# A change to a kernel

A Trainium2 kernel in raw Bass. Each change is traced through the code before it is run; then its result is given, and at the end why.

## The inputs

From the reference program:

~~~python
kernel_name = 'mk_cond_seq_d1_seqx_r2_dfc1d5'
~~~

The reference program's inputs, by name, type and shape:

~~~text
x: float32 [64, 128, 1024]
cond_2048: float32 [64, 1024]
L0_cond_W_ada: float32 [2048, 1024]
L0_cond_b_ada: float32 [2048]
L0_cond_Wq: float32 [1024, 1024]
L0_cond_Wkd: float32 [256, 1024]
L0_cond_Wku: float32 [256, 256]
L0_cond_Wvu: float32 [256, 256]
L0_cond_Wo: float32 [1024, 1024]
~~~

## The kernel

This version passes the check below. Parts that the changes do not touch are left out, as marked.

~~~python
from contextlib import ExitStack
import concourse.bass as bass
from concourse import mybir
ALU = mybir.AluOpType
ACT = mybir.ActivationFunctionType
AX = mybir.AxisListType
F32 = mybir.dt.float32
F32R = mybir.dt.float32r
P = 128
HEAD = 64
HALF = HEAD // 2
KV = 4
# ... lines 13 to 27 stand in the diff
            return ctx.enter_context(nc.sbuf_tensor(name, shape, dt))
        def bank(name):
# ... lines 30 to 78 stand in the diff
        out_stored = sem("out_stored")
# ... lines 80 to 86 stand in the diff
        ckv_done = sem("ckv_done")
        ckvt_done = sem("ckvt_done")
        q_done = sem("q_done")
        kv_done = sem("kv_done")
        kt_done = sem("kt_done")
        qt_done = sem("qt_done")
        s_done = sem("s_done")
        pt_done = sem("pt_done")
        pv_done = sem("pv_done")
        out_done = sem("out_done")
# ... lines 97 to 102 left out
        h_lower = sem("h_lower")
        h_upper = sem("h_upper")
        h_hi = sem("h_hi")
        ht_ready = sem("ht_ready")
        ckv_ready = sem("ckv_ready")
        ckvt_ready = sem("ckvt_ready")
        q_times_table = sem("q_times_table")
        q_ready = sem("q_ready")
        k_times_table = sem("k_times_table")
        k_ready = sem("k_ready")
        kt_ready = sem("kt_ready")
        qt_ready = sem("qt_ready")
        v_ready = sem("v_ready")
        max_ready = sem("max_ready")
        exp_done = sem("exp_done")
        inv_ready = sem("inv_ready")
        probs_ready = sem("probs_ready")
        pt_ready = sem("pt_ready")
# ... lines 121 to 136 stand in the diff
        block = ctx.enter_context(nc.Block())
        @block.sync
        def _(sp):
            def load_x(b):
                if again(b):
                    sp.wait_ge(xt_done, 2 * b)
                sp.dma_start(xs[:, :], x[bass.ds(b, 1), :, :].rearrange("a t c -> (a t) c")
                             ).then_inc(x_loaded, 16)
            def load_chunk(n):
                slot, turn = n % RING, n // RING
                if turn:
                    old = n - RING
                    if old < ADA:
                        sp.wait_ge(ada_done, old + 1)
                    else:
                        sp.wait_ge(lo_split, old - ADA + 1)
                sp.dma_start(ring[:, slot, :], chunk_src(n)).then_inc(chunk_loaded[slot], 16)
            def chunk_src(n):
                if n < KD0:
# ... lines 156 to 166 stand in the diff
                load_chunk(n)
# ... lines 168 to 183 stand in the diff
                    load_x(i + 3)
                for n in range(2):
                    sp.wait_ge(out_added, 2 * i + n + 1)
                    sp.dma_start(out[bass.ds(i, 1), :, n * N2:(n + 1) * N2].rearrange("a t c -> (a t) c"),
                                 res[:, n * N2:(n + 1) * N2]).then_inc(out_stored, 16)
            slot(0, True, True)
            with sp.Fori(1, B - 3) as i:
                slot(i, True, True)
            slot(B - 3, True, True, third=False)
            slot(B - 2, True, False)
            slot(B - 1, False, False)
            sp.wait_ge(out_stored, 32 * B)
        @block.tensor
        def _(pe):
# ... lines 198 to 221 stand in the diff
                        mm = pe.matmul(bank_ap, stationary(s, k), moving(m, k),
                                       start=(k == 0 and (s, m) == PASSES[0]),
                                       stop=(k == n_k - 1 and (s, m) == PASSES[-1]))
                return mm
            def ckv_product(b):
                pe.wait_ge(ht_ready, 2 * b + 2)
                if again(b):
                    pe.wait_ge(v_ready, b)
                split_product(Cb[:, 0:LATENT], lambda s, k: ht[:, s, k, :],
                              lambda m, k: wkd[:, m, k, :], range(KC), KC).then_inc(ckv_done, 1)
            def q_product(b, n, ks):
                if again(b) and 0 in ks:
                    pe.wait_ge(qt_ready, 2 * (b - 1) + n + 1)
                mm = split_product(Q_BANK[n][:, :], lambda s, k: ht[:, s, k, :],
                                   lambda m, k: wq[:, m, k, n * N2:(n + 1) * N2], ks, KC)
                if KC - 1 in ks:
                    mm.then_inc(q_done, 1)
            def ckv_transposes(b):
                pe.wait_ge(ckv_ready, b + 1)
                if again(b):
                    pe.wait_ge(kt_ready, b)
                for k in range(KL):
                    mm = pe.transpose(D[:, k * P:(k + 1) * P], ckv[:, k * P:(k + 1) * P], ident[:, :])
# ... lines 245 to 253 stand in the diff
                    mm = pe.transpose(D[:, p * P:(p + 1) * P], k_nat[:, p * P:(p + 1) * P], ident[:, :])
                mm.then_inc(kt_done, 1)
            def q_transposes(b, n):
                pe.wait_ge(q_ready, 2 * b + n + 1)
                for j in range(4):
                    c = 4 * n + j
# ... lines 260 to 362 stand in the diff
            slot(B - 2, True, False)
            slot(B - 1, False, False)
        @block.scalar
        def _(act):
# ... lines 367 to 441 stand in the diff
            slot(B - 2, True, False)
            slot(B - 1, False, False)
        @block.vector
        def _(dve):
            def row_stats(b):
                dve.wait_ge(x_loaded, 16 * (b + 1))
                for n in range(2):
                    dve.bn_stats(stats[:, n, :], xs[:, n * N2:(n + 1) * N2]).then_inc(half_stats, 1)
            def mean_and_variance(b):
                dve.bn_aggr(mean_var[:, :], stats[:, :, :].rearrange("p a s -> p (a s)")
                            ).then_inc(mean_done, 1)
                dve.wait_ge(mean_done, b + 1)
                dve.tensor_scalar(var_eps[:, :], mean_var[:, 1:2], LN_EPS, None, ALU.add
                                  ).then_inc(var_ready, 1)
            def normalise(b):
# ... lines 457 to 480 stand in the diff
                    dve.wait_ge(q_done, 2 * b)
                for half in range(2):
                    if half == 0:
                        dve.wait_ge(h_lower, b + 1)
                    else:
                        dve.wait_ge(h_upper, b + 1)
                    ks = slice(4 * half, 4 * half + 4)
                    dve.tensor_copy(ht[:, 0, ks, :], h_st[:, ks, :]).then_inc(h_hi, 1)
                for half in range(2):
                    ks = slice(4 * half, 4 * half + 4)
                    dve.wait_ge(h_hi, 2 * b + half + 1)
                    dve.tensor_tensor(ht[:, 1, ks, :], h_st[:, ks, :], ht[:, 0, ks, :].bitcast(F32),
# ... lines 493 to 537 stand in the diff
                dve.tensor_tensor(yt[:, 1, p, :, :], Y_BANK[p][:, :].rearrange("p (j t) -> p j t", t=P),
                                  yt[:, 0, p, :, :].bitcast(F32), ALU.subtract).then_inc(y_ready, 1)
            def add_residual(b, n):
                dve.wait_ge(out_done, 2 * b + n + 1)
                if n == 0:
                    dve.wait_ge(res_loaded, 16 * (b + 1))
                cols = slice(n * N2, (n + 1) * N2)
                dve.tensor_tensor(res[:, cols], Y_BANK[n][:, :], res[:, cols], ALU.add
                                  ).then_inc(out_added, 1)
            row_stats(0)
            dve.wait_ge(half_stats, 2)
# ... lines 549 to 558 stand in the diff
            row_stats(1)
            dve.wait_ge(half_stats, 4)
            mean_and_variance(1)
            for n in range(Q0, O0):
# ... lines 563 to 577 stand in the diff
                if nxt2:
                    row_stats(i + 2)
                    dve.wait_ge(half_stats, 2 * i + 6)
                if nxt:
# ... lines 582 to 604 stand in the diff
            slot(0, True, True)
            with dve.Fori(1, B - 2) as i:
                slot(i, True, True)
            slot(B - 2, True, False)
            slot(B - 1, False, False)
        @block.gpsimd
        def _(pool):
            def inverse_deviation(b):
# ... lines 613 to 632 stand in the diff
                               base=0, pattern=[[-1, P]], channel_multiplier=1).then_inc(ident_ready, 1)
# ... lines 634 to 639 stand in the diff
            add_q(0, 1)
            def slot(i, nxt, nxt2):
                if nxt2:
                    inverse_deviation(i + 2)
                normalise_probs(i, 0)
                normalise_probs(i, 1)
                if nxt:
                    add_q(i + 1, 0)
                    add_k(i + 1)
                normalise_probs(i, 2)
                normalise_probs(i, 3)
                if nxt:
                    add_q(i + 1, 1)
            slot(0, True, True)
            with pool.Fori(1, B - 2) as i:
                slot(i, True, True)
            slot(B - 2, True, False)
            slot(B - 1, False, False)
def rope_tables(tokens):
    import numpy as np
    freqs = (np.float32(1.0) / np.float32(10000.0) ** (np.arange(0, HEAD, 2, dtype=np.float32)
# ... lines 661 to 669 stand in the diff
    from concourse.bass_utils import run_bass_kernel_spmd
    x = np.ascontiguousarray(inputs["x"])
    rows, tokens, width = x.shape
    tiles = width // P
    def by_pairs(w):
        return w.reshape(KV // 2, 2, PER_KV, HEAD, -1).transpose(0, 2, 1, 3, 4).reshape(width, -1)
    w_q = by_pairs(np.asarray(inputs["L0_cond_Wq"])).T
    w_o = by_pairs(np.asarray(inputs["L0_cond_Wo"]).T)
    w_kd = np.asarray(inputs["L0_cond_Wkd"]).T
    w_kv = np.concatenate([np.asarray(inputs["L0_cond_Wku"]).T, np.asarray(inputs["L0_cond_Wvu"]).T], axis=1)
    w_ada = np.asarray(inputs["L0_cond_W_ada"])
    per = width // LATENT
# ... lines 682 to 692 stand in the diff
    arrays = {n: np.ascontiguousarray(a) for n, a in arrays.items()}
    nc = bacc.Bacc("TRN2", target_bir_lowering=False, num_devices=1)
    args = [nc.dram_tensor(n, a.shape, mybir.dt.from_np(a.dtype), kind="ExternalInput").ap()
            for n, a in arrays.items()]
    args.append(nc.dram_tensor("out_y", x.shape, F32, kind="ExternalOutput").ap())
    adaln_gqa_attention(nc, *args)
    return run_bass_kernel_spmd(nc, [arrays], core_ids=[0]).results[0]["out_y"]
~~~

## The check

Each version is built for the chip and then run in the instruction-level simulator with its race detector on. The run must end, and the outputs must be finite and agree with the reference within bounds. A version can fail by a data race, a semaphore race, a deadlock, NaN or inf, wrong values, a read of memory that it has not written, or a refusal by the build. The simulator fills memory that was never written with NaN and refuses most reads of bytes that still belong to an earlier tile.

## Change 1, to the kernel above

~~~diff
--- before.py
+++ after.py
@@ -13,15 +13,17 @@
 PER_KV = 4
 LATENT = 256
 LN_EPS = 1e-5
-RING = 6
+RING = 4
 PASSES = ((0, 0), (0, 1), (1, 0))
+PARTS = 2
 def adaln_gqa_attention(nc: bass.Bass, x, cond_t, w_ada, b_ada, w_q, w_kd, w_kv, w_o, rope, out):
     B, T, C = x.shape
     KC = C // P
     KL = LATENT // P
     N2 = C // 2
     ADA = 2 * KC
-    assert T == P and N2 == 512 and KV * PER_KV * HEAD == C
+    assert T == P and N2 == 512 and KV * PER_KV * HEAD == C and B == HEAD
+    mod_dram = nc.dram_tensor("modulation", [P, B, ADA], F32, kind="Internal").ap()
     ctx = ExitStack()
     with ctx:
         def sb(name, shape, dt=F32):
@@ -30,49 +32,51 @@
             return ctx.enter_context(nc.psum_tensor(name, [P, 512], F32))
         def sem(name):
             return ctx.enter_context(nc.semaphore(name))
-        wq = sb("wq", [P, 2, KC, C], F32R)
-        wo = sb("wo", [P, 2, KC, C], F32R)
-        wkd = sb("wkd", [P, 2, KC, LATENT], F32R)
-        wkv = sb("wkv", [P, KL, 2 * LATENT])
+        wq = sb("wq", [P, PARTS, KC, C], F32R)
+        wo = sb("wo", [P, PARTS, KC, C], F32R)
+        wkd = sb("wkd", [P, PARTS, KC, LATENT], F32R)
+        wkv = sb("wkv", [P, PARTS, KL, 2 * LATENT], F32R)
         ident = sb("ident", [P, P])
-        tables = sb("tables", [P, 4, HEAD])
-        scale1 = sb("scale1", [P, KC, B])
-        shift = sb("shift", [P, KC, B])
-        bias = sb("bias", [P, ADA])
+        tables = sb("tables", [P, 2, HEAD])
         minus_half = sb("minus_half", [P, 1])
         xs = sb("xs", [P, C])
         stats = sb("stats", [P, 2, 6])
         mean_var = sb("mean_var", [P, 2])
         var_eps = sb("var_eps", [P, 1])
         rstd = sb("rstd", [P, 1])
-        ht = sb("ht", [P, 2, KC, P], F32R)
+        mod = sb("mod", [P, ADA])
+        ht = sb("ht", [P, PARTS, KC, P], F32R)
         q_nat = sb("q_nat", [P, C])
         h_st = q_nat[:, :].rearrange("p (k t) -> p k t", t=P)
-        q_rot = sb("q_rot", [P, N2])
-        qt = sb("qt", [P, KC, P])
-        ckv = sb("ckv", [P, LATENT])
-        ckvt = sb("ckvt", [P, KL, P])
+        turned = sb("turned", [P, N2])
+        ckv = turned[:, 0:LATENT]
+        ckvt = sb("ckvt", [P, PARTS, KL, P], F32R)
         k_nat = sb("k_nat", [P, LATENT])
-        k_rot = sb("k_rot", [P, LATENT])
-        kt = sb("kt", [P, 2, P])
+        kt = sb("kt", [P, PARTS, 2, 2 * P], F32R)
         v = sb("v", [P, LATENT])
         neg_max = sb("neg_max", [P, KV * PER_KV])
         sums = sb("sums", [P, KV * PER_KV])
         inv_sums = sb("inv_sums", [P, KV * PER_KV])
-        ring_ctx = ExitStack()
-        ring = ring_ctx.enter_context(nc.sbuf_tensor("ring", [P, RING, C], F32))
-        ring_ctx.close()
-        probs = sb("probs", [P, KV, PER_KV, P])
+        with ExitStack() as early:
+            cond = early.enter_context(nc.sbuf_tensor("cond", [P, KC, B], F32))
+            ada_nat = early.enter_context(nc.sbuf_tensor("ada_nat", [P, 2, N2], F32))
+            bias = early.enter_context(nc.sbuf_tensor("bias", [P, ADA], F32))
+        qt = sb("qt", [P, PARTS, KC, P], F32R)
+        with ExitStack() as early:
+            mod_all = early.enter_context(nc.sbuf_tensor("mod_all", [P, B, ADA], F32))
+        probs = sb("probs", [P, PER_KV, 2, P])
+        with ExitStack() as early:
+            ring = early.enter_context(nc.sbuf_tensor("ring", [P, RING, C], F32))
         pt = sb("pt", [P, 2, PER_KV * P])
-        yt = sb("yt", [P, 2, 2, PER_KV, P], F32R)
+        yt = sb("yt", [P, PARTS, 2, PER_KV, P], F32R)
         res = sb("res", [P, C])
         A, Bk, Cb, D, E, F, G, H = (bank(f"bank_{n}") for n in "abcdefgh")
         Q_BANK = (A, Bk)
         S_BANK = (E, F)
         Y_BANK = (G, H)
-        cond = qt[:, :, 0:B]
         const_loaded = sem("const_loaded")
-        kvw_loaded = sem("kvw_loaded")
+        mod_stored = sem("mod_stored")
+        mod_loaded = sem("mod_loaded")
         chunk_loaded = [sem(f"chunk_loaded{n}") for n in range(RING)]
         x_loaded = sem("x_loaded")
         res_loaded = sem("res_loaded")
@@ -80,7 +84,14 @@
         ident_zero = sem("ident_zero")
         ident_ready = sem("ident_ready")
         ada_done = sem("ada_done")
-        ada_read = sem("ada_read")
+        ada_copied = sem("ada_copied")
+        ada_turned = sem("ada_turned")
+        mod_biased = sem("mod_biased")
+        mod_ready = sem("mod_ready")
+        kt_zeroed = sem("kt_zeroed")
+        ckvt_hi = sem("ckvt_hi")
+        kt_hi = sem("kt_hi")
+        qt_hi = sem("qt_hi")
         hi_split = sem("hi_split")
         lo_split = sem("lo_split")
         xt_done = sem("xt_done")
@@ -121,16 +132,21 @@
         y_hi = sem("y_hi")
         y_ready = sem("y_ready")
         out_added = sem("out_added")
-        N_KD, N_Q, N_O = KC * LATENT // C, KC, KC
-        KD0, Q0, O0 = ADA, ADA + N_KD, ADA + N_KD + N_Q
+        N_KD, N_Q, N_KVW, N_O = KC * LATENT // C, KC, 1, KC
+        KD0, Q0 = ADA, ADA + N_KD
+        KVW0 = Q0 + N_Q
+        O0 = KVW0 + N_KVW
         CHUNKS = O0 + N_O
+        SPLIT_ALL = CHUNKS - ADA
         def split_of(n):
             if n < Q0:
                 per = C // LATENT
                 k = (n - KD0) * per
                 return lambda part: wkd[:, part, k:k + per, :].rearrange("p k n -> p (k n)")
+            if n < KVW0:
+                return lambda part: wq[:, part, n - Q0, :]
             if n < O0:
-                return lambda part: wq[:, part, n - Q0, :]
+                return lambda part: wkv[:, part, :, :].rearrange("p k n -> p (k n)")
             return lambda part: wo[:, part, n - O0, :]
         def again(b):
             return not (isinstance(b, int) and b == 0)
@@ -156,11 +172,13 @@
                     return w_ada[n, :, :]
                 if n < Q0:
                     return w_kd[n - KD0, :, :]
+                if n < KVW0:
+                    return w_q[n - Q0, :, :]
                 if n < O0:
-                    return w_q[n - Q0, :, :]
+                    return w_kv
                 return w_o[n - O0, :, :]
             load_x(0)
-            sp.dma_start(cond, cond_t).then_inc(const_loaded, 16)
+            sp.dma_start(cond[:, :, :], cond_t).then_inc(const_loaded, 16)
             sp.dma_start(bias[:, :], b_ada).then_inc(const_loaded, 16)
             sp.dma_start(tables[:, :, :], rope).then_inc(const_loaded, 16)
             for n in range(KD0):
@@ -168,16 +186,26 @@
             load_x(1)
             for n in range(KD0, O0):
                 load_chunk(n)
-            sp.dma_start(wkv[:, :, :], w_kv).then_inc(kvw_loaded, 16)
-            for n in range(O0, CHUNKS):
+            sp.wait_ge(mod_ready, 2)
+            sp.dma_start(mod_dram, mod_all[:, :, :]).then_inc(mod_stored, 16)
+            for n in range(O0, O0 + RING):
                 load_chunk(n)
             load_x(2)
+            for n in range(O0 + RING, CHUNKS):
+                load_chunk(n)
+            sp.wait_ge(mod_stored, 16)
+            def load_mod(b):
+                sp.wait_ge(h_lower, b)
+                sp.wait_ge(h_upper, b)
+                sp.dma_start(mod[:, :], mod_dram[:, bass.ds(b, 1), :].rearrange("p a m -> p (a m)")
+                             ).then_inc(mod_loaded, 16)
             def slot(i, nxt, nxt2, third=True):
+                if nxt2:
+                    load_mod(i + 2)
                 if again(i):
                     sp.wait_ge(out_stored, 32 * i)
                 else:
-                    sp.wait_ge(lo_split, CHUNKS - ADA)
-                    sp.wait_ge(hi_split, CHUNKS - ADA)
+                    sp.wait_ge(lo_split, SPLIT_ALL)
                 sp.dma_start(res[:, :], x[bass.ds(i, 1), :, :].rearrange("a t c -> (a t) c")
                              ).then_inc(res_loaded, 16)
                 if nxt2 and third:
@@ -198,24 +226,25 @@
             def x_transposes(b):
                 pe.wait_ge(xn_ready, b + 1)
                 for half in range(2):
-                    if again(b):
-                        if half == 0:
-                            pe.wait_ge(h_lower, b)
-                        else:
-                            pe.wait_ge(h_upper, b)
                     for k in range(4):
                         c = 4 * half + k
                         mm = pe.transpose(S_BANK[half][:, k * P:(k + 1) * P], xs[:, c * P:(c + 1) * P],
                                           ident[:, :])
                     mm.then_inc(xt_done, 1)
-            def adaln(m):
-                pe.wait_ge(chunk_loaded[m % RING], 16 * (m // RING + 1))
-                if m >= 2:
-                    pe.wait_ge(ada_read, m - 1)
-                for k in range(KC):
-                    mm = pe.matmul(Y_BANK[m % 2][:, 0:B], ring[:, m % RING, k * P:(k + 1) * P],
-                                   cond[:, k, :], start=(k == 0), stop=(k == KC - 1))
+            def adaln(n):
+                pe.wait_ge(chunk_loaded[n % RING], 16 * (n // RING + 1))
+                k = n % KC
+                for half in range(2):
+                    mm = pe.matmul(Y_BANK[n // KC][half * B:(half + 1) * B, :], cond[:, k, :],
+                                   ring[:, n % RING, half * N2:(half + 1) * N2],
+                                   start=(k == 0), stop=(k == KC - 1))
                 mm.then_inc(ada_done, 1)
+            def ada_transposes(a):
+                pe.wait_ge(ada_copied, a + 1)
+                for j in range(4):
+                    mm = pe.transpose(Q_BANK[a][:, j * P:(j + 1) * P], ada_nat[:, a, j * P:(j + 1) * P],
+                                      ident[:, :])
+                mm.then_inc(ada_turned, 1)
             def split_product(bank_ap, stationary, moving, ks, n_k):
                 for k in ks:
                     for s, m in PASSES:
@@ -245,9 +274,8 @@
                 mm.then_inc(ckvt_done, 1)
             def kv_product(b):
                 pe.wait_ge(ckvt_ready, b + 1)
-                for k in range(KL):
-                    mm = pe.matmul(Cb[:, :], ckvt[:, k, :], wkv[:, k, :], start=(k == 0), stop=(k == KL - 1))
-                mm.then_inc(kv_done, 1)
+                split_product(Cb[:, :], lambda s, k: ckvt[:, s, k, :], lambda m, k: wkv[:, m, k, :],
+                              range(KL), KL).then_inc(kv_done, 1)
             def k_transposes(b):
                 pe.wait_ge(k_ready, b + 1)
                 for p in range(2):
@@ -260,103 +288,101 @@
                     mm = pe.transpose(Q_BANK[n][:, j * P:(j + 1) * P], q_nat[:, c * P:(c + 1) * P],
                                       ident[:, :])
                 mm.then_inc(qt_done, 1)
-            def scores(b, p, after_exp):
+            def scores(b, p):
                 pe.wait_ge(qt_ready, 2 * b + p + 1)
                 if p == 0:
                     pe.wait_ge(kt_ready, b + 1)
-                    pe.wait_ge(h_lower, after_exp)
-                    pe.wait_ge(h_upper, after_exp)
                 else:
-                    pe.wait_ge(exp_done, 4 * b + 2)
+                    pe.wait_ge(pt_ready, 4 * b + 2)
                 for j in range(PER_KV):
-                    for side in range(2):
-                        rows = slice(side * HEAD, (side + 1) * HEAD)
-                        mm = pe.matmul(S_BANK[side][:, j * P:(j + 1) * P], qt[rows, 4 * p + j, :],
-                                       kt[rows, p, :], start=True, stop=True)
-                        if j == PER_KV - 1:
-                            mm.then_inc(s_done, 1)
-            def p_transposes(b, g):
-                pe.wait_ge(probs_ready, 4 * b + g + 1)
-                if g < 2:
-                    pe.wait_ge(exp_done, 4 * b + 4)
-                else:
-                    pe.wait_ge(pt_ready, 4 * b + g - 1)
-                for j in range(PER_KV):
-                    mm = pe.transpose(S_BANK[g % 2][:, j * P:(j + 1) * P], probs[:, g, j, :], ident[:, :])
-                mm.then_inc(pt_done, 1)
-            def pv_product(b, g):
-                pe.wait_ge(pt_ready, 4 * b + g + 1)
-                if g == 0:
+                    for s, m in PASSES:
+                        mm = pe.matmul(S_BANK[j // 2][:, (j % 2) * 2 * P:(j % 2 + 1) * 2 * P],
+                                       qt[:, s, 4 * p + j, :], kt[:, m, p, :],
+                                       start=((s, m) == PASSES[0]), stop=((s, m) == PASSES[-1]))
+                    if j % 2:
+                        mm.then_inc(s_done, 1)
+            def p_transposes(b, p):
+                pe.wait_ge(probs_ready, 4 * b + 2 * p + 2)
+                for side in range(2):
+                    for j in range(PER_KV):
+                        mm = pe.transpose(S_BANK[side][:, j * P:(j + 1) * P], probs[:, j, side, :],
+                                          ident[:, :])
+                    mm.then_inc(pt_done, 1)
+            def pv_product(b, p):
+                if p == 0:
                     pe.wait_ge(v_ready, b + 1)
-                if again(b) and g % 2 == 0:
-                    pe.wait_ge(out_added, 2 * b - 1 + g // 2)
-                elif g == 0:
-                    pe.wait_ge(ada_read, ADA)
-                rows = slice(g % 2 * HEAD, (g % 2 + 1) * HEAD)
-                pe.matmul(Y_BANK[g // 2][rows, :], v[:, g * HEAD:(g + 1) * HEAD], pt[:, g % 2, :],
-                          start=True, stop=True).then_inc(pv_done, 1)
-            def out_product(b, n):
-                for p in range(2):
-                    if n == 0:
-                        pe.wait_ge(y_ready, 2 * b + p + 1)
-                    mm = split_product(Y_BANK[n][:, :], lambda s, c: yt[:, s, c // 4, c % 4, :],
-                                       lambda m, c: wo[:, m, c, n * N2:(n + 1) * N2],
-                                       range(4 * p, 4 * p + 4), KC)
-                mm.then_inc(out_done, 1)
-            def project(b):
-                ckv_product(b)
-                q_product(b, 0, range(0, 4))
-                ckv_transposes(b)
-                q_product(b, 0, range(4, 8))
-                kv_product(b)
+                if again(b):
+                    pe.wait_ge(out_added, 2 * b - 1 + p)
+                for side in range(2):
+                    pe.wait_ge(pt_ready, 4 * b + 2 * p + side + 1)
+                    g = 2 * p + side
+                    pe.matmul(Y_BANK[p][side * HEAD:(side + 1) * HEAD, :], v[:, g * HEAD:(g + 1) * HEAD],
+                              pt[:, side, :], start=True, stop=True).then_inc(pv_done, 1)
+            def out_product(b, n, ks):
+                if n == 0 and ks[0] % 4 == 0:
+                    pe.wait_ge(y_ready, 2 * b + ks[0] // 4 + 1)
+                mm = split_product(Y_BANK[n][:, :], lambda s, c: yt[:, s, c // 4, c % 4, :],
+                                   lambda m, c: wo[:, m, c, n * N2:(n + 1) * N2], ks, KC)
+                if KC - 1 in ks:
+                    mm.then_inc(out_done, 1)
             pe.wait_ge(ident_ready, 1)
             x_transposes(0)
             pe.wait_ge(const_loaded, 48)
-            for m in range(ADA):
-                adaln(m)
-            pe.wait_ge(hi_split, N_KD)
+            for n in range(ADA):
+                adaln(n)
+            for a in range(2):
+                ada_transposes(a)
             pe.wait_ge(lo_split, N_KD)
             ckv_product(0)
+            pe.wait_ge(mod_ready, 2)
             for k in range(KC):
-                pe.wait_ge(hi_split, N_KD + k + 1)
                 pe.wait_ge(lo_split, N_KD + k + 1)
                 q_product(0, 0, [k])
             ckv_transposes(0)
             q_product(0, 1, range(KC))
-            pe.wait_ge(kvw_loaded, 16)
+            pe.wait_ge(lo_split, N_KD + N_Q + N_KVW)
             kv_product(0)
             k_transposes(0)
             q_transposes(0, 0)
             q_transposes(0, 1)
+            pe.wait_ge(h_lower, 1)
+            pe.wait_ge(h_upper, 1)
             x_transposes(1)
-            scores(0, 0, 2)
-            pe.wait_ge(hi_split, CHUNKS - ADA)
-            pe.wait_ge(lo_split, CHUNKS - ADA)
+            pe.wait_ge(h_lower, 2)
+            pe.wait_ge(h_upper, 2)
+            scores(0, 0)
             def slot(i, nxt, nxt2):
                 if nxt:
-                    project(i + 1)
-                scores(i, 1, None)
+                    ckv_product(i + 1)
+                    q_product(i + 1, 0, range(0, 4))
+                    ckv_transposes(i + 1)
+                    q_product(i + 1, 0, range(4, 8))
+                p_transposes(i, 0)
+                if nxt:
+                    kv_product(i + 1)
+                scores(i, 1)
+                pv_product(i, 0)
                 if nxt:
                     q_product(i + 1, 1, range(KC))
                     k_transposes(i + 1)
-                p_transposes(i, 0)
+                    q_transposes(i + 1, 0)
                 p_transposes(i, 1)
-                if nxt:
-                    q_transposes(i + 1, 0)
-                pv_product(i, 0)
+                if not again(i):
+                    pe.wait_ge(lo_split, SPLIT_ALL)
+                out_product(i, 0, range(0, 2))
                 pv_product(i, 1)
-                p_transposes(i, 2)
-                p_transposes(i, 3)
+                out_product(i, 0, range(2, 4))
                 if nxt:
                     q_transposes(i + 1, 1)
-                pv_product(i, 2)
-                pv_product(i, 3)
                 if nxt2:
                     x_transposes(i + 2)
-                out_product(i, 0)
-                out_product(i, 1)
-                if nxt:
-                    scores(i + 1, 0, i + 3 if nxt2 else B)
+                out_product(i, 0, range(4, 8))
+                out_product(i, 1, range(KC))
+                if nxt2:
+                    pe.wait_ge(h_lower, i + 3)
+                    pe.wait_ge(h_upper, i + 3)
+                if nxt:
+                    scores(i + 1, 0)
             slot(0, True, True)
             with pe.Fori(1, B - 2) as i:
                 slot(i, True, True)
@@ -367,75 +393,85 @@
             def split_hi(n):
                 act.wait_ge(chunk_loaded[n % RING], 16 * (n // RING + 1))
                 act.activation(split_of(n)(0), ring[:, n % RING, :], ACT.Copy).then_inc(hi_split, 1)
-            def exps(b, g):
-                act.wait_ge(max_ready, 4 * b + g + 1)
-                if again(b):
-                    act.wait_ge(pt_done, 4 * (b - 1) + g + 1)
-                    act.wait_ge(inv_ready, 2 * (b - 1) + g // 2 + 1)
-                for j in range(PER_KV):
-                    n = PER_KV * g + j
-                    ex = act.activation(probs[:, g, j, :], S_BANK[g % 2][:, j * P:(j + 1) * P], ACT.Exp,
+            def exps(b, e):
+                act.wait_ge(max_ready, 4 * b + e + 1)
+                if again(b) or e >= 2:
+                    act.wait_ge(pt_done, 4 * b + 2 * (e // 2))
+                if again(b):
+                    act.wait_ge(inv_ready, 2 * (b - 1) + e // 2 + 1)
+                for r in range(4):
+                    n = 4 * e + r
+                    ex = act.activation(probs[:, 2 * (e % 2) + r // 2, r % 2, :],
+                                        S_BANK[e % 2][:, r * P:(r + 1) * P], ACT.Exp,
                                         bias=neg_max[:, n:n + 1], accum_out=sums[:, n:n + 1])
                 ex.then_inc(exp_done, 1)
-            def copy_kt(b):
+            def split_kt_hi(b):
                 act.wait_ge(kt_done, b + 1)
-                act.activation(kt[:, :, :], D[:, 0:2 * P], ACT.Copy).then_inc(kt_ready, 1)
-            def copy_qt(b, n):
+                for side in range(2):
+                    rows = slice(side * HEAD, (side + 1) * HEAD)
+                    hi = act.activation(kt[rows, 0, :, side * P:(side + 1) * P],
+                                        D[rows, 0:2 * P].rearrange("d (p s) -> d p s", s=P), ACT.Copy)
+                hi.then_inc(kt_hi, 1)
+            def split_qt_hi(b, n):
                 act.wait_ge(qt_done, 2 * b + n + 1)
-                act.activation(qt[:, 4 * n:4 * n + 4, :], Q_BANK[n][:, :], ACT.Copy).then_inc(qt_ready, 1)
+                act.activation(qt[:, 0, 4 * n:4 * n + 4, :], Q_BANK[n][:, :], ACT.Copy).then_inc(qt_hi, 1)
             def copy_v(b):
                 act.wait_ge(k_times_table, b + 1)
                 if again(b):
                     act.wait_ge(pv_done, 4 * b)
                 act.activation(v[:, :], Cb[:, LATENT:2 * LATENT], ACT.Copy).then_inc(v_ready, 1)
-            def copy_pt(b, g):
-                act.wait_ge(pt_done, 4 * b + g + 1)
-                if again(b) or g >= 2:
-                    act.wait_ge(pv_done, 4 * b + g - 1)
-                act.activation(pt[:, g % 2, :], S_BANK[g % 2][:, :], ACT.Copy).then_inc(pt_ready, 1)
+            def copy_pt(b, p, side):
+                act.wait_ge(pt_done, 4 * b + 2 * p + side + 1)
+                if again(b) or p:
+                    act.wait_ge(pv_done, 4 * b + 2 * p + side - 1)
+                act.activation(pt[:, side, :], S_BANK[side][:, :], ACT.Copy).then_inc(pt_ready, 1)
             def split_y_hi(b, p):
                 act.wait_ge(pv_done, 4 * b + 2 * p + 2)
                 if again(b):
                     act.wait_ge(out_done, 2 * b)
                 act.activation(yt[:, 0, p, :, :], Y_BANK[p][:, :], ACT.Copy).then_inc(y_hi, 1)
-            def modulate_lower(b):
+            def modulate_lower(b, scale, shift):
                 act.wait_ge(xt_done, 2 * b + 1)
                 for k in range(4):
                     h = act.activation(h_st[:, k, :], E[:, k * P:(k + 1) * P], ACT.Identity,
-                                       scale=scale1[:, k, bass.ds(b, 1)], bias=shift[:, k, bass.ds(b, 1)])
+                                       scale=scale(k), bias=shift(k))
                 h.then_inc(h_lower, 1)
-            act.wait_ge(ada_read, ADA)
-            modulate_lower(0)
+            act.wait_ge(mod_ready, 2)
+            modulate_lower(0, lambda k: mod_all[:, 0, k:k + 1], lambda k: mod_all[:, 0, KC + k:KC + k + 1])
             for n in range(KD0, O0):
                 split_hi(n)
-            copy_kt(0)
-            copy_qt(0, 0)
-            copy_qt(0, 1)
+            act.wait_ge(kt_zeroed, 1)
+            split_kt_hi(0)
+            split_qt_hi(0, 0)
+            split_qt_hi(0, 1)
             copy_v(0)
             act.wait_ge(ht_ready, 2)
-            modulate_lower(1)
-            for n in range(O0, CHUNKS):
-                split_hi(n)
-            act.wait_ge(lo_split, CHUNKS - ADA)
+            modulate_lower(1, lambda k: mod_all[:, 1, k:k + 1], lambda k: mod_all[:, 1, KC + k:KC + k + 1])
+            act.wait_ge(mod_stored, 16)
             def slot(i, nxt, nxt2):
-                for g in range(KV):
-                    exps(i, g)
-                if nxt:
-                    copy_kt(i + 1)
-                copy_pt(i, 0)
-                copy_pt(i, 1)
-                if nxt:
-                    copy_qt(i + 1, 0)
-                copy_pt(i, 2)
-                copy_pt(i, 3)
+                exps(i, 0)
+                exps(i, 1)
+                if not again(i):
+                    for n in range(O0, CHUNKS):
+                        split_hi(n)
+                    act.wait_ge(lo_split, SPLIT_ALL)
+                copy_pt(i, 0, 0)
+                copy_pt(i, 0, 1)
+                exps(i, 2)
+                exps(i, 3)
                 split_y_hi(i, 0)
                 if nxt:
-                    copy_qt(i + 1, 1)
+                    split_kt_hi(i + 1)
+                    split_qt_hi(i + 1, 0)
+                copy_pt(i, 1, 0)
+                copy_pt(i, 1, 1)
                 split_y_hi(i, 1)
                 if nxt:
+                    split_qt_hi(i + 1, 1)
                     copy_v(i + 1)
                 if nxt2:
-                    modulate_lower(i + 2)
+                    act.wait_ge(mod_loaded, 16 * (i + 1))
+                    modulate_lower(i + 2, lambda k: mod[:, k:k + 1], lambda k: mod[:, KC + k:KC + k + 1])
             slot(0, True, True)
             with act.Fori(1, B - 2) as i:
                 slot(i, True, True)
@@ -457,24 +493,29 @@
                 dve.wait_ge(rstd_ready, b + 1)
                 dve.tensor_scalar(xs[:, :], xs[:, :], mean_var[:, 0:1], rstd[:, 0:1],
                                   ALU.subtract, ALU.mult).then_inc(xn_ready, 1)
-            def adaln_bias(m):
-                dve.wait_ge(ada_done, m + 1)
-                if m < KC:
-                    dve.tensor_scalar(scale1[:, m, :], Y_BANK[m % 2][:, 0:B], bias[:, m:m + 1], 1.0,
-                                      ALU.add, ALU.add).then_inc(ada_read, 1)
-                else:
-                    dve.tensor_scalar(shift[:, m - KC, :], Y_BANK[m % 2][:, 0:B], bias[:, m:m + 1], None,
-                                      ALU.add).then_inc(ada_read, 1)
+            def copy_ada(a):
+                dve.wait_ge(ada_done, KC * (a + 1))
+                dve.tensor_copy(ada_nat[:, a, :], Y_BANK[a][:, :]).then_inc(ada_copied, 1)
+            def add_ada_bias(a):
+                dve.wait_ge(ada_turned, a + 1)
+                place = mod_all[:, :, a * KC:(a + 1) * KC].rearrange("p b (h j) -> p h j b", h=2)
+                dve.tensor_tensor(place, Q_BANK[a][:, :].rearrange("p (j h b) -> p h j b", h=2, b=B),
+                                  bias[:, a * KC:(a + 1) * KC].rearrange("p (h j o) -> p h j o", h=2, o=1)
+                                  .broadcast_to([P, 2, 4, B]), ALU.add
+                                  ).then_inc(mod_biased if a == 0 else mod_ready, 1)
+                if a == 0:
+                    dve.wait_ge(mod_biased, 1)
+                    dve.tensor_scalar(mod_all[:, :, 0:KC], mod_all[:, :, 0:KC], 1.0, None, ALU.add
+                                      ).then_inc(mod_ready, 1)
             def split_lo(n):
                 dve.wait_ge(hi_split, n - ADA + 1)
                 dve.tensor_tensor(split_of(n)(1), ring[:, n % RING, :], split_of(n)(0).bitcast(F32),
                                   ALU.subtract).then_inc(lo_split, 1)
-            def modulate_upper(b):
+            def modulate_upper(b, scale, shift):
                 dve.wait_ge(xt_done, 2 * b + 2)
                 for k in range(4, 8):
                     h = dve.tensor_scalar(h_st[:, k, :], F[:, (k - 4) * P:(k - 3) * P],
-                                          scale1[:, k, bass.ds(b, 1)], shift[:, k, bass.ds(b, 1)],
-                                          ALU.mult, ALU.add)
+                                          scale(k), shift(k), ALU.mult, ALU.add)
                 h.then_inc(h_upper, 1)
             def split_h(b):
                 if again(b):
@@ -493,45 +534,62 @@
                                       ALU.subtract).then_inc(ht_ready, 1)
             def copy_ckv(b):
                 dve.wait_ge(ckv_done, b + 1)
-                dve.tensor_copy(ckv[:, :], Cb[:, 0:LATENT]).then_inc(ckv_ready, 1)
-            def copy_ckvt(b):
+                if again(b):
+                    dve.wait_ge(q_ready, 2 * b)
+                dve.tensor_copy(ckv, Cb[:, 0:LATENT]).then_inc(ckv_ready, 1)
+            def split_ckvt(b):
                 dve.wait_ge(ckvt_done, b + 1)
-                dve.tensor_copy(ckvt[:, :, :], D[:, 0:LATENT].rearrange("p (k t) -> p k t", t=P)
-                                ).then_inc(ckvt_ready, 1)
+                src = D[:, 0:LATENT].rearrange("p (k t) -> p k t", t=P)
+                dve.tensor_copy(ckvt[:, 0, :, :], src).then_inc(ckvt_hi, 1)
+                dve.wait_ge(ckvt_hi, b + 1)
+                dve.tensor_tensor(ckvt[:, 1, :, :], src, ckvt[:, 0, :, :].bitcast(F32), ALU.subtract
+                                  ).then_inc(ckvt_ready, 1)
+            def split_kt_lo(b):
+                dve.wait_ge(kt_hi, b + 1)
+                for side in range(2):
+                    rows, cols = slice(side * HEAD, (side + 1) * HEAD), slice(side * P, (side + 1) * P)
+                    lo = dve.tensor_tensor(kt[rows, 1, :, cols],
+                                           D[rows, 0:2 * P].rearrange("d (p s) -> d p s", s=P),
+                                           kt[rows, 0, :, cols].bitcast(F32), ALU.subtract)
+                lo.then_inc(kt_ready, 1)
+            def split_qt_lo(b, n):
+                dve.wait_ge(qt_hi, 2 * b + n + 1)
+                cs = slice(4 * n, 4 * n + 4)
+                dve.tensor_tensor(qt[:, 1, cs, :], Q_BANK[n][:, :].rearrange("p (j t) -> p j t", t=P),
+                                  qt[:, 0, cs, :].bitcast(F32), ALU.subtract).then_inc(qt_ready, 1)
             def heads(ap):
                 return ap.rearrange("p (h d) -> p h d", d=HEAD)
-            def turn(src, straight, turned, table, signal):
+            def turn(src, straight, factor, signal):
                 n = heads(src).shape[1]
-                dve.tensor_tensor(heads(straight), heads(src),
-                                  tables[:, table:table + 1, :].broadcast_to([P, n, HEAD]), ALU.mult)
+                dve.scalar_tensor_tensor(heads(straight), heads(src), factor,
+                                         tables[:, 0:1, :].broadcast_to([P, n, HEAD]), ALU.mult, ALU.mult)
                 for a in range(2):
                     mine, other = slice(a * HALF, (a + 1) * HALF), slice((1 - a) * HALF, (2 - a) * HALF)
-                    last = dve.tensor_tensor(heads(turned)[:, :, mine], heads(src)[:, :, other],
-                                             tables[:, table + 1:table + 2, mine].broadcast_to([P, n, HALF]),
-                                             ALU.mult)
+                    last = dve.scalar_tensor_tensor(
+                        heads(turned[:, 0:n * HEAD])[:, :, mine], heads(src)[:, :, other], factor,
+                        tables[:, 1:2, mine].broadcast_to([P, n, HALF]), ALU.mult, ALU.mult)
                 last.then_inc(signal, 1)
             def turn_q(b, n):
                 dve.wait_ge(q_done, 2 * b + n + 1)
-                if again(b) or n:
-                    dve.wait_ge(q_ready, 2 * b + n)
-                turn(Q_BANK[n][:, :], q_nat[:, n * N2:(n + 1) * N2], q_rot[:, :], 0, q_times_table)
+                if n:
+                    dve.wait_ge(k_ready, b + 1)
+                turn(Q_BANK[n][:, :], q_nat[:, n * N2:(n + 1) * N2], 1.0, q_times_table)
             def turn_k(b):
                 dve.wait_ge(kv_done, b + 1)
-                if again(b):
-                    dve.wait_ge(kt_done, b)
-                turn(Cb[:, 0:LATENT], k_nat[:, :], k_rot[:, :], 2, k_times_table)
-            def maxima(b, g):
-                dve.wait_ge(s_done, 4 * b + g + 1)
-                if again(b):
-                    dve.wait_ge(exp_done, 4 * (b - 1) + g + 1)
-                dve.tensor_reduce(neg_max[:, PER_KV * g:PER_KV * (g + 1)],
-                                  S_BANK[g % 2][:, :].rearrange("p (j s) -> p j s", s=P),
+                dve.wait_ge(q_ready, 2 * b + 1)
+                turn(Cb[:, 0:LATENT], k_nat[:, :], HEAD ** -0.5, k_times_table)
+            def maxima(b, e):
+                dve.wait_ge(s_done, 4 * b + e + 1)
+                if again(b):
+                    dve.wait_ge(exp_done, 4 * (b - 1) + e + 1)
+                dve.tensor_reduce(neg_max[:, 4 * e:4 * e + 4],
+                                  S_BANK[e % 2][:, :].rearrange("p (r s) -> p r s", s=P),
                                   AX.X, ALU.max, negate=True).then_inc(max_ready, 1)
             def invert(b, p):
                 dve.wait_ge(exp_done, 4 * b + 2 * p + 2)
                 if again(b):
                     dve.wait_ge(probs_ready, 4 * (b - 1) + 2 * p + 2)
-                cols = slice(2 * p * PER_KV, 2 * (p + 1) * PER_KV)
+                cols = slice(8 * p, 8 * p + 8)
                 dve.reciprocal(inv_sums[:, cols], sums[:, cols]).then_inc(inv_ready, 1)
             def split_y_lo(b, p):
                 dve.wait_ge(y_hi, 2 * b + p + 1)
@@ -549,10 +607,12 @@
             mean_and_variance(0)
             normalise(0)
             dve.wait_ge(const_loaded, 48)
-            for m in range(ADA):
-                adaln_bias(m)
-            dve.wait_ge(ada_read, ADA)
-            modulate_upper(0)
+            copy_ada(0)
+            copy_ada(1)
+            add_ada_bias(0)
+            add_ada_bias(1)
+            dve.wait_ge(mod_ready, 2)
+            modulate_upper(0, lambda k: mod_all[:, 0, k:k + 1], lambda k: mod_all[:, 0, KC + k:KC + k + 1])
             split_h(0)
             for n in range(KD0, Q0):
                 split_lo(n)
@@ -563,15 +623,16 @@
                 split_lo(n)
             normalise(1)
             copy_ckv(0)
-            copy_ckvt(0)
+            split_ckvt(0)
             turn_q(0, 0)
             turn_k(0)
             turn_q(0, 1)
-            dve.wait_ge(qt_done, 2)
-            modulate_upper(1)
+            dve.wait_ge(kt_zeroed, 1)
+            split_kt_lo(0)
+            split_qt_lo(0, 0)
+            split_qt_lo(0, 1)
+            modulate_upper(1, lambda k: mod_all[:, 1, k:k + 1], lambda k: mod_all[:, 1, KC + k:KC + k + 1])
             split_h(1)
-            for n in range(O0, CHUNKS):
-                split_lo(n)
             def slot(i, nxt, nxt2):
                 maxima(i, 0)
                 maxima(i, 1)
@@ -582,23 +643,31 @@
                     copy_ckv(i + 1)
                 if nxt2:
                     mean_and_variance(i + 2)
-                if nxt:
-                    copy_ckvt(i + 1)
                 invert(i, 0)
+                if nxt:
+                    split_ckvt(i + 1)
                 if nxt2:
                     normalise(i + 2)
+                if not again(i):
+                    for n in range(O0, CHUNKS):
+                        split_lo(n)
                 if nxt:
                     turn_q(i + 1, 0)
                     turn_k(i + 1)
                 maxima(i, 2)
                 maxima(i, 3)
                 invert(i, 1)
+                split_y_lo(i, 0)
                 if nxt:
                     turn_q(i + 1, 1)
-                split_y_lo(i, 0)
+                    split_kt_lo(i + 1)
+                    split_qt_lo(i + 1, 0)
                 split_y_lo(i, 1)
-                if nxt2:
-                    modulate_upper(i + 2)
+                if nxt:
+                    split_qt_lo(i + 1, 1)
+                if nxt2:
+                    dve.wait_ge(mod_loaded, 16 * (i + 1))
+                    modulate_upper(i + 2, lambda k: mod[:, k:k + 1], lambda k: mod[:, KC + k:KC + k + 1])
                     split_h(i + 2)
                 add_residual(i, 0)
                 add_residual(i, 1)
@@ -613,20 +682,20 @@
                 pool.wait_ge(var_ready, b + 1)
                 pool.tensor_tensor(rstd[:, :], var_eps[:, :], minus_half[:, :], ALU.pow
                                    ).then_inc(rstd_ready, 1)
-            def normalise_probs(b, g):
-                if g % 2 == 0:
-                    pool.wait_ge(inv_ready, 2 * b + g // 2 + 1)
-                pool.tensor_tensor(probs[:, g, :, :], probs[:, g, :, :],
-                                   inv_sums[:, PER_KV * g:PER_KV * (g + 1)].rearrange("p (j o) -> p j o", o=1)
-                                   .broadcast_to([P, PER_KV, P]), ALU.mult).then_inc(probs_ready, 1)
+            def normalise_probs(b, e):
+                if e % 2 == 0:
+                    pool.wait_ge(inv_ready, 2 * b + e // 2 + 1)
+                tiles = probs[:, 2 * (e % 2):2 * (e % 2) + 2, :, :].rearrange("p j h s -> p (j h) s")
+                pool.tensor_tensor(tiles, tiles, inv_sums[:, 4 * e:4 * e + 4].rearrange("p (r o) -> p r o", o=1)
+                                   .broadcast_to([P, 4, P]), ALU.mult).then_inc(probs_ready, 1)
             def add_q(b, n):
                 pool.wait_ge(q_times_table, 2 * b + n + 1)
                 cols = slice(n * N2, (n + 1) * N2)
-                pool.tensor_tensor(q_nat[:, cols], q_nat[:, cols], q_rot[:, :], ALU.add
+                pool.tensor_tensor(q_nat[:, cols], q_nat[:, cols], turned[:, :], ALU.add
                                    ).then_inc(q_ready, 1)
             def add_k(b):
                 pool.wait_ge(k_times_table, b + 1)
-                pool.tensor_tensor(k_nat[:, :], k_nat[:, :], k_rot[:, :], ALU.add).then_inc(k_ready, 1)
+                pool.tensor_tensor(k_nat[:, :], k_nat[:, :], turned[:, 0:LATENT], ALU.add).then_inc(k_ready, 1)
             pool.memset(ident[:, :], 0.0).then_inc(ident_zero, 1)
             pool.wait_ge(ident_zero, 1)
             pool.affine_select(out=ident[:, :], in_=ident[:, :], compare_op=ALU.not_equal, fill=1.0,
@@ -634,6 +703,7 @@
             pool.memset(minus_half[:, :], -0.5).then_inc(half_set, 1)
             pool.wait_ge(half_set, 1)
             inverse_deviation(0)
+            pool.memset(kt[:, :, :, :].bitcast(F32), 0.0).then_inc(kt_zeroed, 1)
             inverse_deviation(1)
             add_q(0, 0)
             add_k(0)
@@ -661,9 +731,8 @@
                                                        / np.float32(HEAD))).astype(np.float32)
     emb = np.arange(tokens, dtype=np.float32)[:, None] * freqs[None, :]
     cos, sin = np.cos(emb), np.sin(emb)
-    cos = np.concatenate([cos, cos], axis=-1)
-    sin = np.concatenate([-sin, sin], axis=-1)
-    return np.ascontiguousarray(np.stack([cos, sin, cos / 8, sin / 8], axis=1), dtype=np.float32)
+    return np.ascontiguousarray(np.stack([np.concatenate([cos, cos], axis=-1),
+                                          np.concatenate([-sin, sin], axis=-1)], axis=1), dtype=np.float32)
 def kernel(**inputs):
     import numpy as np
     import concourse.bacc as bacc
@@ -682,11 +751,11 @@
     arrays = {
         "in_x": x,
         "in_cond_t": np.asarray(inputs["cond_2048"]).reshape(rows, tiles, P).transpose(2, 1, 0),
-        "in_w_ada": w_ada.reshape(2 * tiles, P, tiles, P).transpose(0, 3, 2, 1).reshape(2 * tiles, P, width),
+        "in_w_ada": w_ada.reshape(2, width, tiles, P).transpose(0, 2, 3, 1).reshape(2 * tiles, P, width),
         "in_b_ada": np.asarray(inputs["L0_cond_b_ada"]).reshape(2 * tiles, P).T,
         "in_w_q": w_q.reshape(tiles, P, width),
         "in_w_kd": w_kd.reshape(tiles // per, per, P, LATENT).transpose(0, 2, 1, 3).reshape(tiles // per, P, width),
-        "in_w_kv": w_kv.reshape(LATENT // P, P, 2 * LATENT).transpose(1, 0, 2),
+        "in_w_kv": w_kv.reshape(LATENT // P, P, 2 * LATENT).transpose(1, 0, 2).reshape(P, width),
         "in_w_o": w_o.reshape(tiles, P, width),
         "in_rope": rope_tables(tokens),
     }
~~~

### Trace

1. Hunks in order.
 - Constants: RING 6→4, PARTS=2, `B == HEAD`, DRAM `mod_dram`.
 - SBUF: wkv, ckvt, kt, qt become two-part F32R; `ckv` aliases `turned`; k_rot, scale1 and shift go. cond/ada_nat/bias lie under qt, mod_all under probs, ring under pt/yt/res.
 - Semaphores: mod_*, ada_*, kt_zeroed and the *_hi ones. Chunks: wkv becomes chunk 26, O0=27, CHUNKS=35.
 - SP: mod store and `load_mod`.
 - PE: adaln transposed, scores on block-diagonal kt, slot reordered.
 - ACT, DVE, Pool: splits, `turn` with a factor, probs reused per pair, kt memset.
 - Host: w_ada, w_kv and rope layouts.

2. Space in bytes (KC=8, B=64). wq+wo 131072, wkd 16384, wkv 8192: 155648. ident and tables 1024: 156672. xs 4096, ht 8192, q_nat 4096, turned 2048, ckvt 2048, k_nat 1024, kt 4096, v 1024: 183296. minus_half, stats, mean_var, var_eps, rstd and mod 132, and three 64-byte statistics 192: 183620. qt 8192, probs 4096, then 16384: 212292. The Trainium skill (SBUF page) gives about 208 KiB = 212992 usable. Rounding the five odd small buffers to 32 adds 124, giving 212416. It fits by a few hundred bytes.

3. Do the early buffers fit their covers? cond 2048 + ada_nat 4096 + bias 64 = 6208, under 8192. mod_all 64·16·4 = 4096 equals probs. ring 4·4096 = 16384 equals pt 4096 + yt 8192 + res 4096.

4. Are the covers written too soon? qt is first written by `split_qt_hi(0, 0)`, after ACT passed `mod_ready` 2; that follows the bias reads, the ada_nat transposes and the cond matmuls. probs is first written by `exps(0, 0)`. ACT holds `act.wait_ge(mod_stored, 16)`, and max_ready 1 follows scores(0,0), which waits `h_upper` 2, so DVE's read of row 1 is over. pt and yt come after ACT's `lo_split, SPLIT_ALL`; res waits the same on SP. Each reuse has its wait.

5. Adaln values. Chunk n = a·8+k is [in, out]; rows half·64+b, column c in ada_nat hold channel half·512+c. Transposed block j at (h b) is tile h·4+j, and `place` writes `mod_all[p, b, a*8 + h*4 + j]`. Bias is indexed alike, and the +1 goes to 0:KC after `mod_biased`. `start` at k=0 for both halves of one bank: the PSUM page says first_mm clears only the written quadrants, and 0–63 and 64–127 are distinct. No group loses its bits. Operands have partition plus three dims.

6. Ring. chunk 4 waits ada_done 1; chunk 20 waits lo_split 1 (old=16); chunk 27 waits lo_split 8 (old=23); chunk 31 waits 12 (old=27); chunk 34 waits 15. SP issues 27..30, then `load_x(2)` (xt_done 4), then 31..34. Does DVE get to chunk 27's split? Before it stand maxima, row_stats(2), copy_ckv(1), mean_and_variance(2), invert, split_ckvt(1) and normalise(2). The splits proceed and SPLIT_ALL = 19 is reached; copy_pt on ACT follows. No cycle.

7. Removed `qt_done, 2` before `modulate_upper(1)`, which writes q_nat's upper half. split_qt_lo(0,1) waits qt_hi 2, which ACT gives after qt_done 2. Removed `kt_done` in turn_k: split_kt_lo(b-1) earlier on DVE waited kt_hi, itself after kt_done. Both are carried by chains.

8. `turned` has three users. copy_ckv(b) waits q_ready 2b, so add_q(b-1,1) has read it. turn_q(b,0) follows split_ckvt(b), which waits ckvt_done, so PE has read ckv. turn_k waits q_ready 2b+1; turn_q(b,1) waits k_ready b+1. Every overwrite has its reader finished.

9. E and F. PE's x_transposes lost its h waits. At b=1 the prologue supplies `h_lower, 1` and `h_upper, 1`. For i+2, the last readers are copy_pt(i,1,·), and pv_product(i,1) waited pt_ready 4i+4 beforehand. scores(i+1,0) then waits h ≥ i+3; at i=B-2 no x transpose occurs and pt_ready covers it. scores(i,1) waits pt_ready 4i+2. p_transposes overwrite after probs_ready, hence after the exps. Bank E's two 256-column groups run one after the other, so the second start does not break an open sum.

10. probs and pt. exps(b,2) waits pt_done 4b+2, after both sides of pair 0 were transposed; exps(b,0) waits 4b. Column 4e+r is used alike for neg_max, sums and inv_sums, with j=2(e%2)+r//2, side=r%2. copy_pt(b,1,0) waits pv_done 4b+1, (b,0,0) waits 4b-1: the last use of that side.

11. kt, qt, D, Cb. Zeros lie in the off-diagonal halves by `pool.memset(kt...bitcast(F32), 0.0)`, and ACT and DVE wait kt_zeroed. For i+1, kt_done and qt_done come from PE transposes placed after scores(i,1); matmuls complete in order, as the TensorE page says. D is rewritten by ckv_transposes after kt_ready, and by k_transposes after ckvt_ready. Cb: kv_product waits ckvt_ready, after copy_ckv; the next ckv_product waits v_ready. Whether a builder checks F32 producers of an F32R operand is unknown; the Trainium skill does not say.

12. Slot order, middle trip i. PE kv_product(i+1) → turn_k → maxima(i,2), while scores(i,1) needs only copy_pt(i,0). ACT then gives exps(i,3), split_y_hi(i,0). DVE: invert, split_y_lo(i,0), turn_q(i+1,1), split_kt_lo. Pool gives add_q(i+1,0) and add_k before probs 2 and 3, which PE needs only after q_transposes(i+1,0). out_product(i,0,0:2) waits y_ready 2i+1, already met. q_transposes(i+1,1) waits add_q(i+1,1), Pool's last. It closes without a loop.

13. load_mod(i+2): SP waits h_lower and h_upper i+2, then increments mod_loaded to 16(i+1), exactly what ACT and DVE await. It runs for i=0..B-3, rows 2..63. The store is confirmed by `mod_stored` first. One transfer is in flight at a time, so the count is unambiguous.

14. Out products: Y_BANK[0] is overwritten after y_ready 2b+1, Y_BANK[1] after 2b+2; pv waits out_added 2b-1 and 2b. The split into 0:2, 2:4, 4:8 keeps start at k=0, and out_done comes with k=7. Transposes between touch other banks. HEAD**-0.5 replaces the /8 tables exactly.

15. Weighing: no fault stands. The riskiest access is the probs write over mod_all, closed by `act.wait_ge(mod_stored, 16)` with PE's `h_lower, 2` and `h_upper, 2`. The remaining doubts are the narrow space margin and the F32 memset under an F32R tensor. The forecast is a pass.

Verdict before the run: it passes the check (chance of passing: 81 in 100).

### Result

The version passed the check.

## Why change 1 passed

A near version deadlocked:

~~~text
DeadlockException: Deadlock detected!
simulate(): machine quiescent with 19 timeline(s) still parked — deadlock:
  core 0 I-119: parked on SemWait { wait: SyncWait { sync_type: semaphore, id: 122, ant_name: Some("lo_split"), wait_mode: sem_ge_imm, wait_value: Some(12), wait_reg: None }, receive_overhead_ns: 0 }
  core 0 I-1253: parked on SemWait { wait: SyncWait { sync_type: semaphore, id: 106, ant_name: Some("chunk_loaded3"), wait_mode: sem_ge_imm, wait_value: Some(128), wait_reg: None }, receive_overhead_ns: 8 }
[cut]
~~~

From that version to this one:

~~~diff
--- before.py
+++ after.py
@@ -189,7 +189,9 @@
             sp.wait_ge(mod_ready, 2)
             sp.dma_start(mod_dram, mod_all[:, :, :]).then_inc(mod_stored, 16)
-            for n in range(O0, CHUNKS):
+            for n in range(O0, O0 + RING):
                 load_chunk(n)
             load_x(2)
+            for n in range(O0 + RING, CHUNKS):
+                load_chunk(n)
             sp.wait_ge(mod_stored, 16)
             def load_mod(b):
~~~

The easiest place to break is the order of loads on SP at the start. In `slot(0, True, True)` DVE runs `row_stats(i + 2)`, which waits for `x_loaded` 48, before its `split_lo` loop over `range(O0, CHUNKS)`. Only `load_x(2)` supplies that 48. Chunks 27 to 30 need `lo_split` 8 to 11, and DVE's prologue gives 11 splits (chunks 16 to 26). Chunk 31 needs `lo_split` 12, the split of chunk 27, which lies behind `row_stats(2)`. So `load_x(2)` must stand before chunk 31, and the loop ending at `O0 + RING` puts it there. `load_x(2)` itself waits only for `xt_done` 4, which PE's prologue gives.

The near version placed all of 27 to 34 ahead of `load_x(2)`. SP stopped at chunk 31, DVE waited for x(2) queued behind it, and neither could move. The message shows `lo_split` at 12, SP's wait for chunk 31, and `chunk_loaded3` at 128, which is `16 * (31 // 4 + 1)`, most likely ACT's `split_hi(31)`. DVE's own wait falls in the cut part.

The kernel before the change also loaded every chunk ahead of `load_x(2)`; there the last splits stood in DVE's prologue, ahead of `row_stats(2)`. The rule, from the code: a queue that waits in program order must not wait on work that needs a later item of that queue.

On a chip. No chip run of this version is shown, and a pass in the simulator leaves that open.

The trace in hindsight. The forecast was right. Step 6 decided it: chunk 31 waits for 12, `load_x(2)` goes out after 27..30, and the DVE work ahead of chunk 27's split is listed with x(2) already issued. Step 12 is false where it says `y_ready` 2i+1 is "already met": `p_transposes(i, 1)` proves only `invert(i, 1)`, and `split_y_lo(i, 0)` follows that on DVE. The wait is live, though it closes no cycle, since its suppliers, ACT's `split_y_hi(i, 0)` and DVE's `split_y_lo(i, 0)`, need from PE only work issued ahead of this wait. The recounted space total stands at 212416 against about 208 KiB. The pass settles two doubts for the build and simulator: the narrow space margin, and the F32 memset under an F32R tensor.

To carry over. When consumers of a ring of loads move behind another wait, compare the first load that needs a consumer's count with the place, on the same issuing queue, of the load that this other wait needs.
